# A change to a kernel

A Trainium2 kernel in raw Bass. Each change is traced through the code before it is run; then its result is given, and at the end why.

## The inputs

The reference program's inputs, by name, type and shape:

~~~text
x: float32 [16, 256, 256]
ctx_1024: float32 [16, 256, 256]
L0_xattn_igate_kernel: float32 [768, 8]
L0_xattn_igate_bias: float32 [8]
L0_xattn_fgate_kernel: float32 [768, 8]
L0_xattn_fgate_bias: float32 [8]
L0_xattn_outnorm_weight: float32 [8, 32]
L0_ffn_w12: float32 [8, 1024, 256]
L0_ffn_w3: float32 [8, 256, 512]
L0_ffn_gate_w: float32 [8, 256]
~~~

## The kernel

This version passes the check below. Parts that the changes do not touch are left out, as marked.

~~~python
from contextlib import ExitStack
import numpy as np
import concourse.bass as bass
from concourse import mybir
ALU = mybir.AluOpType
ACT = mybir.ActivationFunctionType
AX = mybir.AxisListType
F32 = mybir.dt.float32
F32R = mybir.dt.float32r
BF16 = mybir.dt.bfloat16
F16 = mybir.dt.float16
I32 = mybir.dt.int32
U32 = mybir.dt.uint32
P = 128
B, S, E = 16, 256, 256
NH, DH = 8, 32
NE, HID = 8, 512
TOPK = 2
NC = S // P
# ... lines 20 to 24 left out
N = B * S
NT = N // P
TILES = (N * TOPK + NE * (P - 1)) // P
LANES = TILES + TILES % 2
ROWS = N + 2 * P
ROW = E + NE
KH = HID // P
NX = 4
NI = 8
TURNS = 2
KS = float(DH) ** -0.5
LN_EPS, HEAD_EPS, NORM_EPS = 1e-5, 1e-6, 1e-6
PARTS = 3
# ... lines 38 to 43 stand in the diff
AHEAD = slice(P - LEAD * NH, P)
REST = slice(0, P - LEAD * NH)
PIECES = NE * NK * 2
KEPT = PIECES - B
def wait(eng, sem, value):
    if isinstance(value, int) and value <= 0:
        return
    eng.wait_ge(sem, value)
class Steps:
    def __init__(self, eng, sem, base):
        self.eng, self.sem, self.base, self.n = eng, sem, base, 0
    def then(self, ins):
# ... lines 56 to 62 stand in the diff
    table = nc.dram_tensor("token_table", (ROWS, ROW), F32).ap()
    x_t = x.rearrange("(b c p) e -> b p c e", c=NC, p=P)
    ctx_t = ctx.rearrange("(b c p) e -> b p c e", c=NC, p=P)
    ctxv_t = ctxv.rearrange("(b c p) e -> b p c e", c=NC, p=P)
    ctxT_t = ctxT.rearrange("(k p) (b s) -> b p k s", p=P, s=S)
    out_t = out[0:N, :].rearrange("(b c p) e -> b p c e", c=NC, p=P)
    table_t = table[0:N, 0:E].rearrange("(b c p) e -> b p c e", c=NC, p=P)
    with ExitStack() as stack:
        def sb(name, shape, dt=F32, on=None):
            return (on or stack).enter_context(nc.sbuf_tensor(name, shape, dt))
        def sem(name):
            return stack.enter_context(nc.semaphore(name))
        weighs = stack.enter_context(nc.psum_tensor("weighs", [P, 2, 512], F32))
# ... lines 76 to 78 left out
        w12h = sb("w12h", [P, NE, NK, 2 * HID], F32R)
        w12l = sb("w12l", [P, NE, NK, 2 * HID], F32R)
# ... lines 81 to 84 left out
        scores = sb("scores", [P, NT, NE])
        etab = sb("etab", [P, TILES], I32)
        clear = sb("clear", [P, TILES], I32)
        index = sb("index", [P, TILES], U32)
# ... lines 89 to 113 left out
        zrow = sb("zrow", [P, ROW], on=a)
# ... lines 115 to 123 left out
        KN = [sb(f"kn{i}", [P, E], on=m) for i in range(2)]
        AUG = [sb(f"aug{i}", [P, NC, NH, DV], on=m) for i in range(2)]
        VW = [sb(f"vw{i}", [P, NH, DV], on=m) for i in range(2)]
        D, C = (sb(n, [P, 2, HG * P], on=m) for n in ("d", "c"))
        X = [sb(f"x3_{i}", [P, NC, NH, DH], on=m) for i in range(2)]
        TOT = [sb(f"tot{i}", [P, NC * NH, DV], on=m) for i in range(2)]
        X2N = [sb(f"x2n{i}", [P, NC, E], on=m) for i in range(2)]
        X2T = sb("x2t", [P, NC * NK, P], on=m)
        wabs, wden, least, mu, var, z, lnz, sc = (
            sb(n, [P, NC * NH], on=m) for n in ("wabs", "wden", "least", "mu", "var", "z_", "lnz", "sc"))
        st3 = sb("st3", [P, NC, 6], on=m)
        mv3 = sb("mv3", [P, NC, 2], on=m)
# ... lines 136 to 138 left out
        m.close()
        a.close()
# ... lines 141 to 170 stand in the diff
        HD = [sb(f"hd{i}", [P, HID], on=f) for i in range(2)]
        HTH = [sb(f"hth{i}", [P, KH, P], F32R, on=f) for i in range(2)]
        HTL = [sb(f"htl{i}", [P, KH, P], F32R, on=f) for i in range(2)]
        W3H = [sb(f"w3h{i}", [P, KH * E], F32R, on=f) for i in range(2)]
        W3L = [sb(f"w3l{i}", [P, KH * E], F32R, on=f) for i in range(2)]
        MINUS = [t[:, n * HID:(n + 1) * HID] for t in W3H + W3L for n in range(2)]
        YS = [sb(f"ys{i}", [P, E], on=f) for i in range(2)]
        PC = [sb(f"pc{i}", [P, 1], on=f) for i in range(NX)]
        f.close()
        def sems(*names):
            return tuple(sem(n) for n in names)
        def two(name):
            return [sem(f"{name}_{i}") for i in range(2)]
        consts_in, zero_rows, zero_out = sems("consts_in", "zero_rows", "zero_out")
        dve_carrier, pool_carrier = sems("dve_carrier", "pool_carrier")
        gate_out = two("gate_out")
        x1_in, ct1_in = ([sem(f"{n}_{i}") for i in range(4)] for n in ("x1_in", "ct1_in"))
        ln1_steps, ln1_log, ln1_rstd, q_ready, eps_set = sems(
            "ln1_steps", "ln1_log", "ln1_rstd", "q_ready", "eps_set")
        qT_psum, qT_ready, gates_psum, gates_ready, gc_ready = sems(
            "qT_psum", "qT_ready", "gates_psum", "gates_ready", "gc_ready")
        pair_in, pair_dve, pair_act, m_parts, g_parts, g_there, g_rest, parts_out = sems(
            "pair_in", "pair_dve", "pair_act", "m_parts", "g_parts", "g_there", "g_rest", "parts_out")
        abs_ready, log_ready, g_ready, dcol_ready, cols_psum, cols_ready, fm_ready = sems(
            "abs_ready", "log_ready", "g_ready", "dcol_ready", "cols_psum", "cols_ready", "fm_ready")
        wst_in, raw_in, added = two("wst_in"), two("raw_in"), two("added")
        late_in = sems(*(f"late_in_{n}" for n in range(KEPT // 2)))
        w_hi, w_lo, dcol_zero, minus_hi, late_lo = sems("w_hi", "w_lo", "dcol_zero", "minus_hi", "late_lo")
        minus_ready = sem("minus_ready")
        in3, inv3, inx, x_out, row_out = two("in3"), two("inv3"), two("inx"), two("x_out"), two("row_out")
        zeroed, late_consts, y_done, tail_steps = sems("zeroed", "late_consts", "y_done", "tail_steps")
        e_ready, d_ready, s_ready, c_ready = sems("e_ready", "d_ready", "s_ready", "c_ready")
        vw_ready, kv_psum, kvb_ready, pv_group, inter_ready = sems(
            "vw_ready", "kv_psum", "kvb_ready", "pv_group", "inter_ready")
        o0_taken, o1_taken, post_steps, cen_ready, sq_ready = sems(
            "o0_taken", "o1_taken", "post_steps", "cen_ready", "sq_ready")
        z_ready, z_log, nb_ready, sc_ready, mix_steps, x2_ready = sems(
            "z_ready", "z_log", "nb_ready", "sc_ready", "mix_steps", "x2_ready")
        late_steps, var3_log, rstd3, x2n_ready = sems("late_steps", "var3_log", "rstd3", "x2n_ready")
        x2t_psum, x2t_ready, score_psum, score_ready = sems(
            "x2t_psum", "x2t_ready", "score_psum", "score_ready")
        w3_in = two("w3_in")
        r_steps, r_diff, r_exp, r_ones, r_counts, probs_ready, probs_out = sems(
            "r_steps", "r_diff", "r_exp", "r_ones", "r_counts", "probs_ready", "probs_out")
        hots_ready, inverted, tables, codes_in = sems("hots_ready", "inverted", "tables", "codes_in")
# ... lines 216 to 222 stand in the diff
            "ht_psum", "hth_ready", "htl_ready", "y_psum", "ys_ready", "pc_ready")
        w3h_ready, w3l_ready = sems("w3h_ready", "w3l_ready")
# ... lines 225 to 232 left out
        def has(b, back):
            return not isinstance(b, int) or 0 <= b - back < B
        def expert_tiles(eng, step):
            for j in range(NX):
                step(j, j)
            with eng.Fori(1, TILES // NX) as it:
                for x in range(NX):
                    step(it * NX + x, x)
            for x in range(NX):
                step(TILES // NX * NX + x, x)
# ... lines 243 to 254 left out
        def three_parts(eng, ops, src, rows_, counter, base_, lo, hi):
            for q in range(lo, hi):
                from_ = src[rows_, :] if q == 0 else rest[rows_, 0, q - 1, :]
                ops.tensor_copy(parts[rows_, 0, q, :], from_).then_inc(counter, 1)
# ... lines 259 to 265 left out
        def _(sp):
            sp.dma_start(X1[0], x_t[0]).then_inc(x1_in[0], 16)
            sp.dma_start(id_f[:], ident).then_inc(consts_in, 16)
            for dst, src in ((gq, gkq), (gk, gkk), (gv, gkv)):
                sp.dma_start(dst[:], src.rearrange("p (k g) -> p k g", k=NK)).then_inc(consts_in, 16)
            sp.dma_start(X1[1], x_t[1]).then_inc(x1_in[1], 16)
            def later_constants():
                for dst, src in ((ib, ibias), (fb, fbias), (io, iota)):
                    sp.dma_start(dst[:], src).then_inc(late_consts, 16)
                sp.dma_start(gate_w[:], gateT.rearrange("p (k g) -> p k g", k=NK)).then_inc(late_consts, 16)
                sp.dma_start(tri[:], trib.rearrange("p (a q) -> p a q", a=2)).then_inc(late_consts, 16)
                sp.dma_start(onwb[:], onw.rearrange("p (h d) -> p h d", h=NH)).then_inc(late_consts, 16)
                sp.wait_ge(zero_rows, 1)
                for at in (N, N + P):
                    sp.dma_start(table[at:at + P, :], zrow[:]).then_inc(zero_out, 16)
                    sp.dma_start(out[at:at + P, :], zrow[:, 0:E]).then_inc(zero_out, 16)
# ... lines 282 to 301 left out
            def load_gates(b, i):
# ... lines 303 to 305 left out
                sp.dma_start(RM[i][0:PARTS, :, :],
                             negM_dram[:, bass.ds(b * NH, NH), :]).then_inc(in3[i], 16)
# ... lines 308 to 331 left out
            def step(b, i):
# ... lines 333 to 337 left out
                if has(b, 2):
                    sp.wait_ge(s_ready, 2 * NG * (b - 1))
                    sp.dma_start(kept(flat_l, b - 2).rearrange("p k s -> p (k s)"),
                                 w12T[:, bass.ds((b - 2 + KEPT) * HID, HID)]).then_inc(raw_in[i], 16)
                if has(b, 2):
                    wait(sp, x_out[i], 8 * (b - 2 - i))
                    sp.dma_start(X[i][:].rearrange("p c h d -> p c (h d)"), x_t[b - 2]).then_inc(inx[i], 16)
# ... lines 345 to 347 left out
                if isinstance(b, int) and b == LEAD - 2:
                    pair_rows(1)
                if isinstance(b, int) and b == LEAD - 1:
                    sp.wait_ge(parts_out, 32 * (1 + PARTS))
                    sp.wait_ge(zero_out, 64)
            def load_late(n):
                at = (KEPT // 2 + n) * HID
                sp.dma_start(room(flat_l, KEPT // 2 + n, HID), w12T[:, at:at + HID]).then_inc(late_in[n], 16)
            for b in range(B + 3):
                step(b, b % 2)
                if b in (B, B + 1):
                    for n in range(4 * (b - B), 4 * (b - B) + 4):
# ... lines 360 to 372 stand in the diff
                sp.dma_start(W3[i][:], w3T[:, bass.ds(e * (KH * E), KH * E)]).then_inc(w3_in[i], 16)
            def order(j, o):
                at = sp.value_load(clear[0:1, bass.ds(j, 1)], min_val=16, max_val=16 * TILES)
                sp.wait_ge(y_added[1 - o], at)
                sp.sem_inc(may_add, 1)
            sp.wait_ge(etab_ready, 1)
            for i in range(2):
# ... lines 380 to 385 stand in the diff
                if j == 0:
                    sp.sem_inc(may_add, 1)
# ... lines 388 to 392 left out
            with sp.Fori(2, (TILES - 2) // 2) as it:
# ... lines 394 to 396 left out
            for j in range((TILES - 2) // 2 * 2, TILES):
                if j + 2 < TILES:
# ... lines 399 to 401 left out
        def _(act):
# ... lines 403 to 406 left out
            def high(piece, src, count, arrived):
                act.wait_ge(arrived, count)
                nc.scalar.copy(flat_h[:, bass.ds(piece * HID, HID)], src).then_inc(w_hi, 1)
            def stage1(b, x):
# ... lines 411 to 414 left out
                if has(b, 1):
                    a_ = b - 1
                    act.wait_ge(qT_psum, a_ + 1)
                    nc.scalar.copy(kept(flat_h, a_).rearrange("p k s -> p (k s)"), bank[o][:]).then_inc(qT_ready, 1)
                if has(b, 2):
# ... lines 420 to 422 left out
                    nc.scalar.copy(GS1[i][:], bank[2 + i][0:2 * NH, 0:S]).then_inc(gates_ready, 1)
# ... lines 424 to 438 left out
            def gate_parts(part, lo, hi):
                rows_ = (AHEAD, REST)[part]
                for q in range(lo, hi):
                    act.wait_ge(g_rest, PARTS * part + q + 1)
                    src = g[rows_, :] if q == 0 else rest[rows_, 1, q - 1, :]
                    nc.scalar.copy(parts[rows_, 1, q, :], src).then_inc(g_parts, 1)
            def decays(part):
# ... lines 446 to 449 left out
                nc.scalar.activation(dcol[rows_, 1, :], negM[rows_, P:S], ACT.Exp, bias=M[rows_, P - 1:P])
                nc.scalar.activation(dcol[rows_, 2:4, :].rearrange("p a s -> p (a s)"), mx[rows_, :], ACT.Exp,
                                     scale=-1.0).then_inc(dcol_ready, 1)
            nc.scalar.preload_act_table_set("natural_log_exp_and_others")
            act.wait_ge(eps_set, 1)
            for b in range(B + 3):
                stage1(b, b % 4)
                if b == 9:
                    act.wait_ge(late_consts, 16 * N_LATE)
                    forget(0)
# ... lines 460 to 473 left out
            def step(b, i):
# ... lines 475 to 480 left out
                if has(b, 0):
                    act.wait_ge(kv_psum, b + 1)
                    wait(act, inter_ready, b - 1)
                    for j in range(HG):
                        lo, hi = j * DH, (j + 1) * DH
                        kv = bank[6][lo:hi, 0:NG * HG * DV].rearrange("p (n j d) -> p n j d", n=NG, j=HG)
                        nc.scalar.mul(KVB[i][lo:hi, :, j, :], kv[:, :, j, :], KS).then_inc(kvb_ready, 1)
                if has(b, 3):
                    act.wait_ge(x2t_psum, b - 2)
                    wait(act, score_psum, b - 3)
                    nc.scalar.copy(X2T[:].rearrange("p k s -> p (k s)"), bank[7][:]).then_inc(x2t_ready, 1)
                if has(b, 0):
                    weights(b, 1)
                if isinstance(b, int) and b == 0:
                    forget(1)
                if has(b, 1):
                    act.wait_ge(cen_ready, b)
                    wait(act, row_out[o], 8 * (b - 1 - o))
                    wait(act, x2t_psum, b - 2)
                    nc.scalar.activation(X2N[o][:].rearrange("p c (h d) -> p (c h) d", h=NH),
                                         TOT[o][:, :, 0:DH], ACT.Square).then_inc(sq_ready, 1)
                if has(b, 2):
                    act.wait_ge(late_steps, 2 * NC * (b - 1))
                    power(rs3[:], lnv3[:], mv3[:, :, 1], 0, var3_log, b - 1, rstd3)
                if has(b + 1, 0):
                    weights(b + 1, 0)
# ... lines 507 to 509 left out
                    act.wait_ge(z_log, b)
                    wait(act, y_done, b - 1)
                    nc.scalar.activation(sc[:], lnz[:], ACT.Exp, scale=-0.5).then_inc(sc_ready, 1)
                if has(b, 2):
                    act.wait_ge(nb_ready, b - 1)
                    for c in range(NC):
                        ins = nc.scalar.activation(X2N[i][:, c, :], X[i][:, c].rearrange("p h d -> p (h d)"),
                                                   ACT.Identity, bias=nb3[:, c:c + 1], scale=rs3[:, c:c + 1])
                    ins.then_inc(x2n_ready, 1)
                if isinstance(b, int) and b == 1:
                    gate_parts(1, 0, 2)
                    decays(1)
                    gate_parts(1, 2, 3)
# ... lines 523 to 531 left out
                if has(b, 2):
                    act.wait_ge(x2n_ready, b - 1)
                    act.dma_start(out_t[b - 2], X[i][:].rearrange("p c h d -> p c (h d)")).then_inc(x_out[i], 16)
                    act.dma_start(table_t[b - 2], X2N[i][:]).then_inc(row_out[i], 16)
# ... lines 536 to 543 left out
            nc.scalar.activation(ex[:], first[:], ACT.Exp).then_inc(r_exp, 1)
            def expert(j, x):
                i, o = x % 2, 1 - x % 2
                up, ahead, down = stages(j)
                if up:
                    act.wait_ge(up_ready, 2 * j + 1)
                    wait(act, hd_ready, j - 1)
                    nc.scalar.activation(SG[i][:], bank[2 * i][:], ACT.Silu).then_inc(sg_ready, 1)
                if down:
                    act.wait_ge(ht_psum, j)
                    wait(act, y_psum, j - 2)
                    nc.scalar.copy(HTH[o][:].rearrange("p k s -> p (k s)"), bank[5][:]).then_inc(hth_ready, 1)
                if ahead:
                    act.wait_ge(xt_psum, j + 2)
                    wait(act, up_ready, 2 * j)
                    nc.scalar.copy(XH[o][:].rearrange("p k s -> p (k s)"), bank[4][:, 0:E]).then_inc(xh_ready, 1)
                if up:
# ... lines 561 to 580 stand in the diff
            v = nc.vector
            v.memset(zeros, 0.0).then_inc(pair_dve, 1)
            v.memset(eps[:, 0:1], LN_EPS)
            v.memset(eps[:, 1:2], HEAD_EPS).then_inc(eps_set, 1)
            v.memset(zrow[:], 0.0).then_inc(zero_rows, 1)
            v.memset(dcol, 0.0).then_inc(dcol_zero, 1)
            dve.wait_ge(consts_in, 16 * N_CONST)
            v.tensor_tensor(gc[:], gk[:], gv[:], ALU.add).then_inc(gc_ready, 1)
            def statistics(counter, b, rows_, st_, mv_):
                for c in range(NC):
                    v.bn_stats(st_[:, c, :], rows_[:, c]).then_inc(counter, 1)
# ... lines 592 to 623 left out
            def maxima(part):
# ... lines 625 to 629 left out
                v.tensor_tensor(mx[rows_, :], cs[rows_, :], M[rows_, :], ALU.add).then_inc(g_ready, 1)
                assert st.n == K2, st.n
            def columns(part, from_):
# ... lines 633 to 637 left out
                v.tensor_scalar(cols[:, 2:4, lo:hi], at[:, 2:4], NORM_EPS, LARGEST,
                                ALU.add, ALU.min).then_inc(cols_ready, 1)
# ... lines 640 to 653 left out
            def te(t):
                return t[:].rearrange("p (t e) -> p t e", e=NE)
# ... lines 656 to 674 left out
            def step(b, i):
                pb, lb, o = b - 1, b - 2, 1 - i
# ... lines 677 to 680 left out
                def combine(c):
                    for r_ in range(2):
# ... lines 683 to 686 left out
                        v.scalar_tensor_tensor(C[:, r_, :], dots[:, r_, :], KS, D[:, r_, :],
                                               ALU.mult, ALU.mult).then_inc(c_ready, 1)
                if isinstance(b, int) and b == B + 1:
# ... lines 690 to 698 left out
                    v.tensor_tensor(rows_, rows_, last_vals, ALU.add).then_inc(x2_ready, 1)
                if post:
                    dve.wait_ge(inter_ready, b)
                    dve.wait_ge(pv_group, NC * b)
                    wait(dve, x2_ready, pb - 1)
# ... lines 704 to 706 left out
                    v.tensor_tensor(tot_[:, NH:, :], tot_[:, NH:, :],
                                    bank[5][:, 0:NH * DV].rearrange("p (h d) -> p h d", h=NH),
                                    ALU.add).then_inc(o1_taken, 1)
# ... lines 710 to 713 left out
                if post:
# ... lines 715 to 719 left out
                    v.scalar_tensor_tensor(wden[:].rearrange("p (c h) -> p c h", c=NC),
                                           wabs[:].rearrange("p (c h) -> p c h", c=NC), NORM_EPS,
                                           cols[:, 2:4, bass.ds(pb * NH, NH)], ALU.add, ALU.max)
                    st.then(v.scalar_tensor_tensor(vals, heads(mu), -1.0 / DH, vals, ALU.mult, ALU.add))
                    dve.sem_inc(cen_ready, 1)
                    st.then(v.scalar_tensor_tensor(least[:], wden[:], HEAD_EPS, wden[:], ALU.mult, ALU.mult))
                if late:
                    dve.wait_ge(x2_ready, lb + 1)
                    statistics(late_steps, lb, X[i][:].rearrange("p c h d -> p c (h d)"), st3, mv3)
                if has(b, 0):
                    combine(1)
                if isinstance(b, int) and b == 0:
                    preactivation(1)
                    maxima(1)
                if post:
                    dve.wait_ge(sq_ready, b)
                    st.then(v.tensor_reduce(var[:], X2N[o][:].rearrange("p c (h d) -> p (c h) d", h=NH), AX.X, ALU.add))
                    v.scalar_tensor_tensor(z[:], var[:], 1.0 / DH, least[:], ALU.mult, ALU.add).then_inc(z_ready, 1)
                    assert st.n == K3, st.n
                if late:
                    dve.wait_ge(rstd3, lb + 1)
                    v.scalar_tensor_tensor(nb3[:], mv3[:, :, 0], -1.0, rs3[:], ALU.mult, ALU.mult).then_inc(nb_ready, 1)
                if isinstance(b, int) and b == 1:
                    three_parts(dve, v, negM, REST, m_parts, 2 * PARTS - 1, 0, PARTS)
                if isinstance(b, int) and b == B + 2:
# ... lines 745 to 747 left out
                if has(b, 3):
                    dve.wait_ge(score_psum, b - 2)
                    v.tensor_copy(scores[:, bass.ds((b - 3) * NC, NC), :],
                                  bank[6][:, NH * DV:NH * DV + NC * NE].rearrange("p (c e) -> p c e", c=NC)
# ... lines 752 to 754 left out
            def over_all(t):
                return t[:].unsqueeze(2).broadcast_to([P, NT, NE])
            def probabilities():
                dve.wait_ge(r_exp, 1)
# ... lines 759 to 767 stand in the diff
            def tile_turns():
                dve.wait_ge(past_psum, 1)
                dve.wait_ge(etab_ready, 1)
                st.then(v.tensor_copy(count[0:1, :], bank[3][0:1, 0:TILES]))
                st.then(v.tensor_tensor(turns[0:1, 1:], count[0:1, 1:], count[0:1, 0:TILES - 1], ALU.not_equal))
                st.then(v.memset(clear[0:1, 0:1], 16))
                dve.wait_ge(slot_consts, 32)
                v.scalar_tensor_tensor(clear[0:1, 1:], turns[0:1, 1:], 16.0, floor16[0:1, 1:],
                                       ALU.mult, ALU.add).then_inc(clear_ready, 1)
            v.memset(zer[:], 0.0)
            dve.wait_ge(score_ready, B)
            top2(EARLY, NT)
            v.tensor_tensor(abf[:], oh1[:], oh2[:], ALU.add).then_inc(r_ones, 1)
            v.tensor_tensor(first[:], m2[:], m1[:], ALU.subtract).then_inc(r_diff, 1)
            dve.wait_ge(r_counts, 1)
            rank = bank[0][:, 0:SCN]
            tot = bank[0][:, SCN:2 * SCN]
            for e in range(NE):
                ins = v.tensor_tensor_scan(te(cum)[:, :, e], tot.rearrange("p (t e) -> p t e", e=NE)[:, :, e], zer[:],
                                           0.0, ALU.add, ALU.add)
            st.then(ins)
            st.then(v.tensor_scalar(nei[:], te(cum)[:, NT - 1, :], float(P - 1), None, ALU.add))
            st.then(v.tensor_scalar(neb[:], nei[:], 7, None, ALU.arith_shift_right))
            st.then(v.tensor_copy(nef[:], neb[:]))
            st.then(v.memset(base[:, 0:1], 0.0))
            st.then(v.tensor_tensor_scan(base[:, 1:], nef[:], zer[:, 0:NE], 0.0, ALU.add, ALU.add))
            st.then(v.tensor_tensor(slotS[:], cum[:], tot, ALU.subtract))
# ... lines 795 to 822 stand in the diff
            token = bank[1][:, 0:TILES]
            st.then(v.scalar_tensor_tensor(fil[:], token, 0.0, spare[:], ALU.is_equal, ALU.mult))
# ... lines 825 to 830 stand in the diff
                v.tensor_tensor(XL[i][:].rearrange("p k s -> p (k s)"), bank[4][:, 0:E],
                                XH[i][:].bitcast(F32).rearrange("p k s -> p (k s)"),
                                ALU.subtract).then_inc(xl_ready, 1)
            def expert(j, x):
                i, o = x % 2, 1 - x % 2
                up, ahead, down = stages(j)
                if down:
                    dve.wait_ge(hth_ready, j)
                    wait(dve, y_psum, j - 2)
                    v.tensor_tensor(HTL[o][:].rearrange("p k s -> p (k s)"), bank[5][:],
                                    HTH[o][:].bitcast(F32).rearrange("p k s -> p (k s)"),
                                    ALU.subtract).then_inc(htl_ready, 1)
                if up:
                    dve.wait_ge(sg_ready, j + 1)
                    dve.wait_ge(up_ready, 2 * (j + 1))
                    wait(dve, ht_psum, j - 1)
                    v.tensor_tensor(HD[i][:], SG[i][:], bank[2 * i + 1][:], ALU.mult).then_inc(hd_ready, 1)
                if ahead:
                    low(j + 1, 1 - i)
                if down:
                    dve.wait_ge(y_psum, j)
                    dve.wait_ge(pc_ready, j)
                    wait(dve, y_added[o], 8 * (j - 1 - o))
                    v.tensor_scalar(YS[o][:], bank[6][:, 0:E], PC[(x - 1) % NX][:, 0:1], None, ALU.mult).then_inc(ys_ready, 1)
                if up:
                    dve.wait_ge(w3h_ready, j + 1)
                    wait(dve, y_psum, j - 1)
                    v.tensor_tensor(W3L[i][:], W3[i][:], W3H[i][:].bitcast(F32), ALU.subtract).then_inc(w3l_ready, 1)
# ... lines 859 to 862 left out
        def _(pool):
# ... lines 864 to 868 left out
            def load_w(piece, i, count):
                wait(pool, w_lo, count)
                pool.sem_inc(pool_carrier, 1)
                q.dma_start(wst[i][:], w12T[:, bass.ds(piece * HID, HID)]).then_inc(wst_in[i], 16)
# ... lines 873 to 905 left out
            def weighted(b, i):
                pool.wait_ge(inv3[i], loaded(b, i, LOADSV))
                wait(pool, kv_psum, b - 1)
                q.tensor_tensor(VW[i][:], AUG[i][:, 0],
                                cols[:, 0, bass.ds(b * NH, NH)].unsqueeze(2).broadcast_to([P, NH, DV]),
                                ALU.mult).then_inc(vw_ready, 1)
            def step(b, i):
                pb, o = b - 2, 1 - i
                if has(b, 2) and not (isinstance(b, int) and b == B + 1):
                    parts_ = [TOT[i][:, c * NH:(c + 1) * NH, 0:DH] for c in range(NC)]
                    pool.wait_ge(sc_ready, pb + 1)
                    for c in range(NC):
                        ins = q.tensor_tensor(parts_[c], parts_[c], sc[:, c * NH:(c + 1) * NH].unsqueeze(2)
                                              .broadcast_to([P, NH, DH]), ALU.mult).then_inc(mix_steps, 1)
                    for c in range(NC):
                        pool.wait_ge(mix_steps, 2 * NC * pb + c + 1)
                        if c == NC - 1:
                            pool.sem_inc(y_done, 1)
                        q.tensor_tensor(parts_[c], parts_[c], onwb[:], ALU.mult).then_inc(mix_steps, 1)
                    pool.wait_ge(inx[i], 8 * (pb - i) + 16)
                    for c in range(NC):
                        pool.wait_ge(mix_steps, 2 * NC * pb + NC + c + 1)
                        ins = q.tensor_tensor(X[i][:, c], X[i][:, c], parts_[c], ALU.add)
                    ins.then_inc(x2_ready, 1)
                if has(b, 3):
                    pool.wait_ge(minus_ready, b - 2)
                    q.dma_start(flat_l[:, bass.ds((b - 3 + KEPT) * HID, HID)], minus[o][:],
                                accum_op=ALU.add).then_inc(added[o], 16)
# ... lines 934 to 942 left out
            for n in range(KEPT // 2):
                pool.wait_ge(minus_hi, n + 1)
                q.dma_start(flat_l[:, (W1 + n) * HID:(W1 + n + 1) * HID], MINUS[n].bitcast(F32), accum_op=ALU.add).then_inc(late_lo, 16)
            def gather(j):
                x = j % NX
                wait(pool, xt_psum, j - NX + 1)
                wait(pool, pc_ready, j - NX + 1)
                q.indirect_dma_start(out=XG[x][:], out_offset=None, in_=table,
                                     in_offset=bass.IndirectOffsetOnAxis(ap=index[:, j:j + 1], axis=0)
                                     ).then_inc(xg_in[x], 16)
            def add(j):
                o = j % 2
                pool.wait_ge(ys_ready, j + 1)
                pool.wait_ge(may_add, j + 1)
# ... lines 957 to 969 stand in the diff
                if j >= 1:
                    add(j - 1)
            for o in range(2):
                pool.wait_ge(y_added[o], 16 * ((TILES + 1 - o) // 2))
        @block.tensor
        def _(pe):
            mm = nc.tensor.matmul
            pe.wait_ge(consts_in, 16 * N_CONST)
# ... lines 978 to 1037 left out
            def values(b, i, c):
# ... lines 1039 to 1044 left out
                for h in range(NH):
# ... lines 1046 to 1048 left out
                    from_ = (hg * 2 + j % 2) * P
# ... lines 1050 to 1052 left out
            def step(b, i):
# ... lines 1054 to 1063 left out
                if late:
                    pe.wait_ge(x2n_ready, b - 2)
                    pe.wait_ge(o1_taken, min(b, B) if isinstance(b, int) else b)
# ... lines 1067 to 1087 left out
                if late:
                    pe.wait_ge(x2t_ready, b - 2)
                    wait(pe, score_ready, b - 3)
                    pe.wait_ge(kvb_ready, min(HG * (b + 1), HG * B) if isinstance(b, int) else HG * (b + 1))
# ... lines 1092 to 1108 left out
            mm(bank[0][:, SCN:2 * SCN], tri[:, 1, :], abf[:], start=True, stop=True).then_inc(r_counts, 1)
# ... lines 1110 to 1119 left out
            def rows(j, x):
                pe.wait_ge(xg_in[x], (16 // NX) * (j - x) + 16)
# ... lines 1122 to 1125 left out
            def expert(j, x):
                i, o = x % 2, 1 - x % 2
                up, ahead, down = stages(j)
                def half_up(half):
                    acc = bank[2 * i + half][:]
                    for k in range(NK):
                        wh = w12h[:, bass.ds(e, 1), k, half * HID:(half + 1) * HID].rearrange("p a h -> p (a h)")
                        wl = w12l[:, bass.ds(e, 1), k, half * HID:(half + 1) * HID].rearrange("p a h -> p (a h)")
                        mm(acc, XH[i][:, k, :], wl, start=(k == 0), stop=False)
                        mm(acc, XL[i][:, k, :], wh, start=False, stop=False)
                        ins = mm(acc, XH[i][:, k, :], wh, start=False, stop=(k == NK - 1))
                    ins.then_inc(up_ready, 1)
                if up:
                    e = pe.value_load(etab[0:1, bass.ds(j, 1)], min_val=0, max_val=NE - 1)
                    pe.wait_ge(xl_ready, j + 1)
                    wait(pe, hd_ready, j - 1)
                    half_up(0)
                if down:
                    pe.wait_ge(hd_ready, j)
                    wait(pe, htl_ready, j - 1)
                    for k in range(KH):
                        ins = nc.tensor.transpose(bank[5][:, k * P:(k + 1) * P], HD[o][:, k * P:(k + 1) * P], id_f[:])
                    ins.then_inc(ht_psum, 1)
                if up:
                    half_up(1)
                if ahead:
                    rows(j + 1, (x + 1) % NX)
                if down:
                    acc = bank[6][:, 0:E]
                    pe.wait_ge(hth_ready, j)
                    pe.wait_ge(w3l_ready, j)
                    wait(pe, ys_ready, j - 1)
                    for k in range(KH):
                        mm(acc, HTH[o][:, k, :], W3L[o][:, k * E:(k + 1) * E], start=(k == 0), stop=False)
                        mm(acc, HTH[o][:, k, :], W3H[o][:, k * E:(k + 1) * E], start=False, stop=False)
                    pe.wait_ge(htl_ready, j)
                    for k in range(KH):
                        ins = mm(acc, HTL[o][:, k, :], W3H[o][:, k * E:(k + 1) * E], start=False, stop=(k == KH - 1))
                    ins.then_inc(y_psum, 1)
# ... lines 1165 to 1171 left out
            for i in range(2):
                pe.wait_ge(added[i], 16 * (B // 2))
# ... lines 1174 to 1180 stand in the diff
    import ml_dtypes
    import concourse.bacc as bacc
    from concourse.bass_utils import run_bass_kernel_spmd as run
    bf = ml_dtypes.bfloat16
    a = {k: np.asarray(v) for k, v in dict(
        x=x, ctx=ctx_1024, ik=L0_xattn_igate_kernel, ib=L0_xattn_igate_bias, fk=L0_xattn_fgate_kernel,
        fb=L0_xattn_fgate_bias, onw=L0_xattn_outnorm_weight, w12=L0_ffn_w12, w3=L0_ffn_w3,
        gate=L0_ffn_gate_w).items()}
    ctx2 = a["ctx"].reshape(N, E)
    gk = np.concatenate([a["ik"], a["fk"]], axis=1).reshape(3, NK, P, 2 * NH).transpose(0, 2, 1, 3).reshape(3, P, -1)
    p, q = np.arange(P)[:, None], np.arange(P)[None, :]
    token = p + P * np.arange(NT)[None, :]
    key, row = np.arange(S) % P, np.arange(HALF)[:, None]
    lgc = np.ones((MROWS, 2, S), np.float32)
    lgc[GROWS:MROWS - 1] = np.stack([key[None] == row, key[None] == row + HALF], axis=1)
    lgc[MROWS - 1] = np.stack([key >= HALF, np.zeros(S)])
    rmc = np.full((MROWS, NH, S), MASKED, np.float32)
    rmc[PARTS:GROWS] = np.tile(np.eye(NH)[:, :, None], (PARTS, 1, S))
    rmc[GROWS:MROWS - 1] = np.where(row > np.arange(S) % HALF, MASKED, 0.0)[:, None]
    ins = {
        "x": a["x"].reshape(N, E),
        "ctx": ctx2,
        "ctxv": np.concatenate([ctx2.reshape(N, NH, DH), np.ones((N, NH, 1), np.float32)], axis=2).reshape(N, NH * DV),
        "ctxT": ctx2.T,
        "gkq": gk[0], "gkk": gk[1], "gkv": gk[2],
        "ibias": np.tile(a["ib"], B)[:, None],
        "fbias": np.tile(a["fb"], B)[:, None],
        "onw": np.broadcast_to(a["onw"].reshape(1, E), (P, E)),
        "w12T": a["w12"].transpose(2, 0, 1).reshape(NK, P, NE, 2 * HID).transpose(1, 2, 0, 3).reshape(P, -1),
        "w3T": a["w3"].transpose(2, 0, 1).reshape(KH, P, NE, E).transpose(1, 2, 0, 3).reshape(P, -1),
        "gateT": np.concatenate([a["gate"].T.reshape(NK, P, NE).transpose(1, 0, 2),
                                 np.zeros((P, NK, WIDE * DV - NE), np.float32)], axis=2).reshape(P, -1),
        "ident": np.eye(P, dtype=np.float32),
        "lgc": lgc.reshape(MROWS, -1).astype(bf),
        "rmc": rmc.reshape(MROWS, -1).astype(bf),
# ... lines 1216 to 1221 stand in the diff
        "spares": (N + 1 + P * (np.arange(TILES) % 2)[None, :] + p).astype(np.float32),
    }
    nc = bacc.Bacc("TRN2", target_bir_lowering=False, num_devices=1)
    arrays, args = {}, []
    for name, v in ins.items():
        arrays["in_" + name] = np.ascontiguousarray(v)
        args.append(nc.dram_tensor("in_" + name, v.shape, mybir.dt.from_np(v.dtype), kind="ExternalInput").ap())
    args.append(nc.dram_tensor("out_rows", _OUT, F32, kind="ExternalOutput").ap())
    build(nc, *args)
    r = run(nc, [arrays], core_ids=[0])
    return r.results[0]["out_rows"][0:N].reshape(B, S, E)
~~~

## The check

Each version is built for the chip and then run in the instruction-level simulator with its race detector on. The run must end, and the outputs must be finite and agree with the reference within bounds. A version can fail by a data race, a semaphore race, a deadlock, NaN or inf, wrong values, a read of memory that it has not written, or a refusal by the build. The simulator fills memory that was never written with NaN and refuses most reads of bytes that still belong to an earlier tile. The race detector takes semaphore waits and drains, with what follows from them, as order. Queue order serves between TensorE's matmuls and transposes, except in the row-tile case below; on another engine it does not order a compute instruction's write after an earlier compute instruction's read, whatever the distance. It also counts as data races, when nothing orders them, two engines on one PSUM bank and 32-partition quadrant, reads included; two matmuls from different row tiles of one tiling mode into one bank and quadrant; and two Pool instructions in which different Q7 cores both read or both write the same 16 partitions, the cores being counted from each operand's start partition. A wait on an engine's compute instruction covers its earlier compute instructions. Most reads of SBUF or PSUM bytes last written under another tensor's name are refused, padding included.

## Change 1, to the kernel above

~~~diff
--- before.py
+++ after.py
@@ -38,6 +38,7 @@
 MASKED = -1e30
 LARGEST = 1e12
 HALF = P // 2
+ROOM = (1 << 14) - P
 GROWS = PARTS * (NH + 1)
 MROWS = GROWS + HALF + 1
 LEAD = 4
@@ -56,7 +57,7 @@
         ins.then_inc(self.sem, 1)
         self.n += 1
         self.eng.wait_ge(self.sem, self.base + self.n)
-def build(nc, x, ctx, ctxv, ctxT, gkq, gkk, gkv, ibias, fbias, onw, w12T, w3T, gateT, ident, lgc, rmc, trib, iota, lanes, codes, places, floors, spares, out):
+def build(nc, x, ctx, ctxv, ctxT, gkq, gkk, gkv, ibias, fbias, onw, w12T, w3T, gateT, ident, lgc, rmc, trib, iota, lanes, tens, codes, places, floors, spares, out):
     gate_dram = nc.dram_tensor("gate_scratch", (B, 2 * NH, S), F32).ap()
     negM_dram = nc.dram_tensor("negM_scratch", (PARTS, B * NH, S), BF16).ap()
     g_dram = nc.dram_tensor("g_scratch", (B, PARTS, NH, S), BF16).ap()
@@ -141,30 +142,36 @@
         early.close()
         f = ExitStack()
         W3 = [sb(f"w3_{i}", [P, KH * E], on=f) for i in range(2)]
+        SCN = NT * NE
+        chosen = sb("chosen", [P, TOPK * SCN], on=f)
+        ex, den2, p1, p2 = (sb(n, [P, NT], on=f) for n in ("ex", "den2", "p1", "p2"))
+        pa, pb, pw = (sb(n, [P, SCN], on=f) for n in ("pa", "pb", "pw"))
         r = ExitStack()
-        SCN = NT * NE
         def rt(name, w, dt=F32):
             return sb(name, [P, w], dt, on=r)
-        m1, m2, first, ex, den2, p1, p2, zer = (
-            rt(n, NT) for n in ("m1", "m2", "first", "ex", "den2", "p1", "p2", "zer"))
-        ta, tb, oh1, oh2, s2, pw, cum, slotS = (
-            rt(n, SCN) for n in ("ta", "tb", "oh1", "oh2", "s2", "pw", "cum", "slotS"))
+        m1, m2, first, zer = (rt(n, NT) for n in ("m1", "m2", "first", "zer"))
+        ta, tb, s2, cum, slotS = (rt(n, SCN) for n in ("ta", "tb", "s2", "cum", "slotS"))
+        both = rt("both", TOPK * SCN)
+        oh1, oh2 = (chosen[:, k * SCN:(k + 1) * SCN] for k in range(TOPK))
         abf = rt("abf", SCN, BF16)
-        slot = rt("slot", TOPK * NT)
-        j16, p16 = (rt(n, TOPK * NT, BF16) for n in ("j16", "p16"))
-        sloti, sj, sp_ = (rt(n, TOPK * NT, I32) for n in ("sloti", "sj", "sp_"))
+        slot, sloti = rt("slot", TOPK * NT), rt("sloti", TOPK * NT, I32)
+        place_turn = sb("place_turn", [P, 2, TOPK * NT], I32, on=r)
+        pj16 = sb("pj16", [P, 2, TOPK * NT], BF16, on=r)
+        p16, j16 = pj16[:, 0], pj16[:, 1]
         nef, base = rt("nef", NE), rt("base", NE + 1)
         nei, neb = rt("nei", NE, I32), rt("neb", NE, I32)
         OHP = [sb(f"ohp{i}", [P, P, NI], F16, on=r) for i in range(TURNS)]
         OHN = [sb(f"ohn{i}", [P, LANES, NI], F16, on=r) for i in range(TURNS)]
         SAME = [sb(f"same{i}", [P, LANES, NI], F16, on=r) for i in range(TURNS)]
         lane16, code = sb("lane16", [P, P, NI], BF16, on=r), rt("code", TOPK * NT, F16)
+        tile16 = sb("tile16", [P, LANES, NI], BF16, on=r)
         place, ge, past = rt("place", 1), rt("ge", NE - 1), rt("past", 1)
         wrap = rt("wrap", TILES)
         fil, count, turns = rt("fil", TILES), rt("count", TILES), rt("turns", TILES)
         floor16, spare = rt("floor16", TILES), rt("spare", TILES)
         r.close()
         XG = [sb(f"xg{i}", [P, ROW], on=f) for i in range(NX)]
+        XP = [sb(f"xp{i}", [P, ROW], on=f) for i in range(NX - 1)]
         XH = [sb(f"xh{i}", [P, NK, P], F32R, on=f) for i in range(2)]
         XL = [sb(f"xl{i}", [P, NK, P], F32R, on=f) for i in range(2)]
         SG = [sb(f"sg{i}", [P, HID], on=f) for i in range(2)]
@@ -216,7 +223,7 @@
         same_ready, past_ready, past_psum, etab_ready = sems("same_ready", "past_ready", "past_psum", "etab_ready")
         clear_ready, may_add, slot_consts, mask_rows = sems("clear_ready", "may_add", "slot_consts", "mask_rows")
         y_added = two("y_added")
-        xg_in = [sem(f"xg_in_{i}") for i in range(NX)]
+        xg_in, xp_in = [sem(f"xg_in_{i}") for i in range(NX)], sem("xp_in")
         xt_psum, xh_ready, xl_ready, up_ready, sg_ready, hd_ready = sems(
             "xt_psum", "xh_ready", "xl_ready", "up_ready", "sg_ready", "hd_ready")
         ht_psum, hth_ready, htl_ready, y_psum, ys_ready, pc_ready = sems(
@@ -360,13 +367,11 @@
                         load_late(n)
             sp.wait_ge(pv_group, NC * B)
             sp.dma_start(lane16[:], lanes.rearrange("p (q m) -> p q m", m=NI)).then_inc(codes_in, 16)
+            sp.dma_start(tile16[:], tens.rearrange("p (q m) -> p q m", m=NI)).then_inc(codes_in, 16)
             sp.dma_start(code[:], codes).then_inc(codes_in, 16)
             sp.dma_start(place[:], places).then_inc(codes_in, 16)
             sp.dma_start(floor16[:], floors).then_inc(slot_consts, 16)
             sp.dma_start(spare[:], spares).then_inc(slot_consts, 16)
-            sp.wait_ge(probs_ready, 1)
-            sp.dma_start(table[0:N, E:ROW].rearrange("(t p) e -> p t e", p=P),
-                         pw[:].rearrange("p (t e) -> p t e", e=NE)).then_inc(probs_out, 16)
             def load_w3(j, i):
                 wait(sp, w3l_ready, j - 1)
                 e = sp.value_load(etab[0:1, bass.ds(j, 1)], min_val=0, max_val=NE - 1)
@@ -380,6 +385,9 @@
                 sp.wait_ge(added[i], 16 * (B // 2))
             load_w3(0, 0)
             load_w3(1, 1)
+            sp.wait_ge(probs_ready, 1)
+            sp.dma_start(table[0:N, E:ROW].rearrange("(t p) e -> p t e", p=P),
+                         pw[:].rearrange("p (t e) -> p t e", e=NE)).then_inc(probs_out, 16)
             sp.wait_ge(clear_ready, 1)
             for j in range(4):
                 load_w3(j + 2, j % 2)
@@ -561,20 +569,26 @@
                     act.wait_ge(w3_in[i], 8 * (j - i) + 16)
                     wait(act, y_psum, j - 1)
                     nc.scalar.copy(W3H[i][:], W3[i][:]).then_inc(w3h_ready, 1)
+                if isinstance(j, int) and j == 0:
+                    weigh(0, 0)
                 if ahead:
                     weigh(j + 1, (x + 1) % NX)
             def weigh(j, x):
-                act.wait_ge(xg_in[x], (16 // NX) * (j - x) + 16)
+                if isinstance(j, int) and j < NX - 1:
+                    act.wait_ge(xp_in, 16 * (NX - 1))
+                    from_ = XP[x]
+                else:
+                    act.wait_ge(xg_in[x], (16 // NX) * (j - x) + 16)
+                    from_ = XG[x]
                 wait(act, ys_ready, j - NX + 1)
                 e = act.value_load(etab[0:1, bass.ds(j, 1)], min_val=0, max_val=NE - 1)
-                nc.scalar.copy(PC[x][:], XG[x][:, bass.ds(e + E, 1)]).then_inc(pc_ready, 1)
+                nc.scalar.copy(PC[x][:], from_[:, bass.ds(e + E, 1)]).then_inc(pc_ready, 1)
             act.wait_ge(past_psum, 1)
             nc.scalar.copy(etab[0:1, :], bank[3][0:1, 0:TILES]).then_inc(etab_ready, 1)
             act.wait_ge(etab_ready, 1)
             act.wait_ge(tables, 1)
             act.wait_ge(xt_psum, 1)
             nc.scalar.copy(XH[0][:].rearrange("p k s -> p (k s)"), bank[4][:, 0:E]).then_inc(xh_ready, 1)
-            weigh(0, 0)
             expert_tiles(act, expert)
         @block.vector
         def _(dve):
@@ -759,9 +773,9 @@
                 st.then(v.tensor_scalar(den2[:], ex[:], 1.0, None, ALU.add))
                 st.then(v.reciprocal(p1[:], den2[:]))
                 st.then(v.tensor_tensor(p2[:], ex[:], p1[:], ALU.mult))
-                st.then(v.tensor_tensor(te(ta), te(oh1), over_all(p1), ALU.mult))
-                st.then(v.tensor_tensor(te(tb), te(oh2), over_all(p2), ALU.mult))
-                v.tensor_tensor(pw[:], ta[:], tb[:], ALU.add).then_inc(probs_ready, 1)
+                st.then(v.tensor_tensor(te(pa), te(oh1), over_all(p1), ALU.mult))
+                st.then(v.tensor_tensor(te(pb), te(oh2), over_all(p2), ALU.mult))
+                v.tensor_tensor(pw[:], pa[:], pb[:], ALU.add).then_inc(probs_ready, 1)
             def tile_experts():
                 st.then(v.tensor_scalar(ge[:], base[:, 1:NE], place[:, 0:1], None, ALU.is_le))
                 v.tensor_reduce(past[:], ge[:], AX.X, ALU.add).then_inc(past_ready, 1)
@@ -795,28 +809,27 @@
             st.then(v.tensor_tensor(slotS[:], slotS[:], rank, ALU.add))
             st.then(v.scalar_tensor_tensor(te(slotS), base[:, 0:NE].unsqueeze(1).broadcast_to([P, NT, NE]), float(P),
                                            te(slotS), ALU.mult, ALU.add))
-            for k, oh in enumerate((oh1, oh2)):
-                st.then(v.tensor_tensor(ta[:], oh[:], slotS[:], ALU.mult))
-                st.then(v.tensor_reduce(slot[:].rearrange("p (t k) -> p t k", k=TOPK)[:, :, k], te(ta), AX.X, ALU.add))
+            st.then(v.tensor_tensor(both[:].rearrange("p (k n) -> p k n", k=TOPK),
+                                    chosen[:].rearrange("p (k n) -> p k n", k=TOPK),
+                                    slotS[:].unsqueeze(1).broadcast_to([P, TOPK, SCN]), ALU.mult))
+            st.then(v.tensor_reduce(slot[:].rearrange("p (t k) -> p k t", k=TOPK),
+                                    both[:].rearrange("p (k t e) -> p k t e", k=TOPK, e=NE), AX.X, ALU.add))
             st.then(v.tensor_copy(sloti[:], slot[:]))
-            v.tensor_scalar(sj[:], sloti[:], 7, None, ALU.arith_shift_right)
-            st.then(v.tensor_scalar(sp_[:], sloti[:], P - 1, None, ALU.bitwise_and))
-            v.tensor_copy(j16[:], sj[:])
-            st.then(v.tensor_copy(p16[:], sp_[:]))
+            v.tensor_scalar(place_turn[:, 0], sloti[:], P - 1, None, ALU.bitwise_and)
+            st.then(v.tensor_scalar(place_turn[:, 1], sloti[:], ROOM, None, ALU.bitwise_and))
+            st.then(v.tensor_copy(pj16[:], place_turn[:]))
             def hots(m):
                 i, cut = m % TURNS, slice(m * NI, (m + 1) * NI)
                 def over(t, n):
                     return t[:, cut].unsqueeze(1).broadcast_to([P, n, NI])
                 wait(dve, inverted, m - TURNS + 1)
-                v.tensor_tensor(SAME[i][:], lane16[:, 0:LANES, :], over(j16, LANES), ALU.is_equal).then_inc(same_ready, 1)
+                v.tensor_tensor(SAME[i][:], tile16[:], over(j16, LANES), ALU.is_equal).then_inc(same_ready, 1)
                 v.tensor_tensor(OHP[i][:], lane16[:], over(p16, P), ALU.is_equal)
                 dve.wait_ge(same_ready, m + 1)
                 v.tensor_tensor(OHN[i][:], SAME[i][:], over(code, LANES), ALU.mult).then_inc(hots_ready, 1)
-            dve.wait_ge(codes_in, 48)
+            dve.wait_ge(codes_in, 64)
             tile_experts()
             for m in range(TOPK * NT // NI):
-                if m == 1:
-                    probabilities()
                 hots(m)
             tile_turns()
             dve.wait_ge(inverted, TOPK * NT // NI)
@@ -825,6 +838,7 @@
             st.then(v.tensor_scalar(wrap[:], token, 0.0, float(N + 1), ALU.is_lt, ALU.mult))
             st.then(v.scalar_tensor_tensor(count[:], token, -1.0, wrap[:], ALU.add, ALU.add))
             v.tensor_tensor(index[:], count[:], fil[:], ALU.add).then_inc(tables, 1)
+            probabilities()
             def low(j, i):
                 dve.wait_ge(xh_ready, j + 1)
                 wait(dve, up_ready, 2 * (j - 1))
@@ -957,13 +971,17 @@
                 q.indirect_dma_start(out=out, out_offset=bass.IndirectOffsetOnAxis(ap=index[:, j:j + 1], axis=0),
                                      in_=YS[o][:], in_offset=None, compute_op=ALU.add).then_inc(y_added[o], 16)
             pool.wait_ge(tables, 1)
-            pool.wait_ge(probs_out, 16)
             for i in range(2):
                 pool.wait_ge(x_out[i], 16 * (B // 2))
                 pool.wait_ge(row_out[i], 16 * (B // 2))
             pool.wait_ge(zero_out, 64)
             for j in range(NX - 1):
                 gather(j)
+            pool.wait_ge(probs_out, 16)
+            for j in range(NX - 1):
+                q.indirect_dma_start(out=XP[j][:], out_offset=None, in_=table,
+                                     in_offset=bass.IndirectOffsetOnAxis(ap=index[:, j:j + 1], axis=0)
+                                     ).then_inc(xp_in, 16)
             for j in range(TILES + 1):
                 if j + NX - 1 < TILES:
                     gather(j + NX - 1)
@@ -1174,7 +1192,8 @@
             pe.wait_ge(late_lo, 16 * (KEPT // 2))
             rows(0, 0)
             busy(6)
-            expert_tiles(pe, expert)
+            for j in range(TILES + 1):
+                expert(j, j % NX)
 _OUT = (ROWS, E)
 def kernel(x, ctx_1024, L0_xattn_igate_kernel, L0_xattn_igate_bias, L0_xattn_fgate_kernel,
            L0_xattn_fgate_bias, L0_xattn_outnorm_weight, L0_ffn_w12, L0_ffn_w3, L0_ffn_gate_w):
@@ -1216,6 +1235,7 @@
         "trib": np.concatenate([p < q, np.ones((P, P))], axis=1).astype(bf),
         "iota": np.broadcast_to(q, (P, P)).astype(np.float32),
         "lanes": np.broadcast_to(np.repeat(np.arange(P), NI), (P, P * NI)).astype(bf),
+        "tens": np.broadcast_to(np.repeat(P * np.arange(LANES), NI), (P, LANES * NI)).astype(bf),
         "codes": np.repeat(np.where(token < N // 2, token + 1, token - N), TOPK, axis=1).astype(np.float16),
         "places": p.astype(np.float32),
         "floors": np.broadcast_to(16 * np.maximum((np.arange(TILES) - 1) // 2, 0), (P, TILES)).astype(np.float32),
~~~

### Trace

1. Hunks in order.
 - `ROOM` is (1<<14)-128 = 16256.
 - `build` takes a new input, `tens`.
 - `chosen`, `ex`, `den2`, `p1`, `p2`, `pa`, `pb`, `pw` move from stack `r` to stack `f`. `both`, `place_turn`, `pj16`, `tile16` and `XP[0..2]` are new.
 - Semaphore `xp_in` is added.
 - SP loads `tile16` (`codes_in` now reaches 64). The DMA of `pw` into `table[0:N, E:ROW]` moves after `load_w3(0,0)` and `load_w3(1,1)`.
 - ACT moves `weigh(0,0)` into `expert(0)`. For j < 3, `weigh` reads `XP`.
 - DVE merges the slot arithmetic, and `probabilities()` moves behind the increment of `tables`.
 - Pool issues three gathers before its wait on `probs_out`, then three more into `XP`.
 - The PE expert loop is unrolled. The host builds `tens`.

2. Slot numbers. N = 4096, NT = 32, TILES = (8192+1016)//128 = 71, LANES = 72. The largest slot is 71*128-1 = 9087, below 16384, so `sloti & 16256` equals 128*tile. Is a multiple of 128 exact in bf16? 128*71 = 9088 has a 7-bit significand, so it is. `tens` is `P * np.arange(LANES)` repeated NI times, and `is_equal` compares like with like. The low part is `& 127`, against `lane16`. This closes.

3. Slot reduction. `both` is (k, n) = (2, 256), `chosen` times broadcast `slotS`. The reduce writes `slot` as "p k t" and reads "p k t e", so the shapes are 2x32 against 2x32x8. Both one-hots were written by `top2` before `r_ones`, and each later step passes through `st.then`. The first `place_turn` write has no increment, but the second has one and its wait covers the earlier one. `pj16` is therefore read after both halves are written.

4. Layout, bytes from the start of `f`. Old: W3 8192, eight NT buffers to 9216, eight SCN buffers to 17408, small ones with padding to 19360, then `OHP` at 19360. New: `chosen` to 10240, four NT buffers to 10752, `pa,pb,pw` to 13824, `m1..zer` to 14336, five SCN buffers to 19456, `both` to 21504, `abf` to 22016, `slot,sloti` to 22528, `place_turn` to 23040, `pj16` to 23296, 132 more and padding to 23456.

5. The old figures in step 4 need a second look: abf ends at 17920, `slot` 18176, `j16,p16` 18432, three I32 buffers 19200, then 132 and padding give 19360. So `OHP` moves by 4096 bytes, and `lane16` with it, from 25988 to 30084. Could `lane16`, loaded after `pv_group`, now lie on a live attention buffer? The contents of `early` and part of `m` are left out, so this cannot be settled.

6. The later part of `f` also moves. `XG` starts at 13824 instead of 8192, and three `XP` of 264*4 = 1056 bytes come in. `W3H` and `W3L`, which hold `MINUS`, move up by 5632+3168 = 8800 bytes. Who touches those bytes late in attention is partly in left-out lines. The whole space total cannot be formed either; `f` ends near 60144 and `w12h`/`w12l` take 131072, against about 208 KiB. Nothing printed shows an overflow.

7. Does a gather into `XG` at 13824..18048 overwrite `first`, which ACT reads for `ex`, now that DVE's wait on `r_exp` comes after `tables`? `tile_turns` runs `dve.wait_ge(etab_ready, 1)`, and ACT's increment of `etab_ready` comes after its Exp. The gathers wait for `tables`, so that read is covered. `probabilities` reads only `chosen`, `ex` and its own buffers in `f`, which `XG` and `XP` do not touch. This closes.

8. `codes_in`: four loads of 16 give 64, and DVE waits for 64. The old three gave 48. It matches.

9. Gathers. Pool waits `tables`, `x_out`, `row_out` and `zero_out` = 64, then runs `for j in range(NX - 1): gather(j)`. Each has `in_=table` with `out=XG[x][:]`, width ROW = 264, so it reads columns 0..263 of the indexed rows. Who writes columns 256..263 of rows 0..4095? `table_t` is `table[0:N, 0:E]`, columns 0..255 only. The zero rows cover N and above. Only SP's `pw` DMA writes `table[0:N, E:ROW]`.

10. Is that write ordered with gathers 0, 1 and 2? SP waits `probs_ready`, which DVE raises after `tables`. Pool waits `probs_out` only after issuing the three gathers, and no SP wait names their completion `xg_in`. The Trainium skill's DMA page says that DMAs are ordered only by waiting on a completion semaphore. So the gather read and the `pw` write of the same DRAM columns are unordered. The removed `pool.wait_ge(probs_out, 16)` was what ordered them.

11. Do the values matter? For j = 0, 1, 2 `weigh` takes the weight from `XP[x]` after `xp_in` reaches 48, and `XP` is gathered after `probs_out`. If `rows` transposes only the first E columns (its lines are left out), the stale columns in `XG` reach no result. The memory accesses still conflict. A gather that runs early also reads DRAM never written in columns 256..263.

12. Later gathers. `gather(3)` onward follow Pool's wait on `probs_out`, so their read is ordered. For x = 0, `gather(4)` waits `xt_psum` 1 and `pc_ready` 1. ACT's `weigh(3)` waits `xg_in[3]` at (16//4)*0+16 = 16. At j = 67, x = 3, the target is 4*64+16 = 272, the 17th gather of that slot. The counts agree.

13. Deadlock. SP's first two W3 loads have no `w3l_ready` wait, then `probs_ready` comes from DVE without needing SP again. ACT at expert 0 waits `up_ready` 1, `xt_psum` 2, `w3_in[0]` 16, then `xp_in` 48. Pool reaches that after `probs_out`. DVE needs `pc_ready` first at j = 1. No cycle.

14. PE loop: the old form covered 0..3, 4..67 and 68..71; the new form covers 0..71, with the same x. Integer j leaves the wait values unchanged.

15. Ranking. The certain fault is the pair of step 10: three gathers read `table[.., E:ROW]` with nothing ordering them against SP's write of those columns, on any schedule. The never-written read of those bytes is a second form of the same fault and depends on the gather running first. Layout aliasing from steps 5 and 6 stays open. The forecast is a data race on `token_table`. The main doubt is whether the check follows the source rows of an indirect gather, as the values themselves may stay right.

Verdict before the run: it fails with a data race (chance of passing: 23 in 100).

### Result

The version produced NaN or inf.

~~~text
NonfiniteError: token_table has 1024 nan elements, 3.0303030303030303% of the runs that the gather moves
~~~

## Trying a fix

Steps 9 to 11 found it. The 3.0303 % is NE/ROW = 8/264, and the 1024 `nan` elements are 128 rows times 8 columns: one early gather into `XG` read `token_table` columns 256..263 before SP's `pw` write. Those columns need a defined value, and that write must follow the three reads.

~~~diff
--- before.py
+++ after.py
@@ -190,4 +190,5 @@
             return [sem(f"{name}_{i}") for i in range(2)]
         consts_in, zero_rows, zero_out = sems("consts_in", "zero_rows", "zero_out")
+        zero_probs = sem("zero_probs")
         dve_carrier, pool_carrier = sems("dve_carrier", "pool_carrier")
         gate_out = two("gate_out")
@@ -284,4 +285,7 @@
                 sp.dma_start(onwb[:], onw.rearrange("p (h d) -> p h d", h=NH)).then_inc(late_consts, 16)
                 sp.wait_ge(zero_rows, 1)
+                sp.dma_start(table[0:N, E:ROW].rearrange("(t p) e -> p t e", p=P),
+                             zrow[:, 0:NT * NE].rearrange("p (t e) -> p t e", e=NE)).then_inc(zero_probs, 16)
+                sp.wait_ge(zero_probs, 16)
                 for at in (N, N + P):
                     sp.dma_start(table[at:at + P, :], zrow[:]).then_inc(zero_out, 16)
@@ -387,4 +391,6 @@
             load_w3(1, 1)
             sp.wait_ge(probs_ready, 1)
+            for x in range(NX - 1):
+                sp.wait_ge(xg_in[x], 16)
             sp.dma_start(table[0:N, E:ROW].rearrange("(t p) e -> p t e", p=P),
                          pw[:].rearrange("p (t e) -> p t e", e=NE)).then_inc(probs_out, 16)
~~~

The zero write lands before SP issues the DMAs that bring `zero_out` to 64, so Pool's gathers follow it. SP then waits for `xg_in[0]` to `xg_in[2]` before writing `pw`. The next increments of those semaphores come after `probs_out`, so there is neither a cycle nor a miscount. `zrow` has 264 columns and 256 are read. One semaphore is added and no SBUF. The open layout questions of steps 5 and 6 are the main risk. Chance of passing: 77 in 100.

The patched version passed the check.

The run confirms that the non-finite report is gone; the patched version was not run on a chip. No run tested the zero write or the `xg_in` waits alone. The patch also adds more order than the gathers need: SP stops at `zero_probs` before its other zero stores. A Pool wait before `gather(0)` would order the gathers after the zero write. But `zrow` lies on stack `a`, whose bytes later tensors may take, so those bytes may be written again only once the zero write is complete. It gives up any overlap of the `pw` store with the three early gathers.

## Why change 1 failed

The deciding rule is the check's: memory that was never written is NaN, and the message shows that a gather moving it is refused, whether or not anything uses the values. Before the change, Pool's `pool.wait_ge(probs_out, 16)` stood ahead of every gather, so each row was complete when it was read.

On a chip the fault looks harmless: `weigh` takes the first three weights from `XP`, and only E columns are copied from `bank[4]`. The lines of `rows` are left out, so this is likely rather than shown. If so, the patch changes no result on a chip: the zero write only gives the checker a defined value, and the `xg_in` waits order accesses to columns whose early copies are not used.

The trace in hindsight. Step 9 found the cause. Step 11 called the result a read of DRAM never written, and step 15 then ranked it below the race as "a second form of the same fault". The assumption was that the race would be reported first. The check states that unwritten memory is NaN, and Pool issues the gathers on `tables` while DVE still has the chain in `probabilities()` to run, so the NaN read was the likely order.

The race of step 10 holds by the code: nothing orders the `pw` write with those gathers. No run reported it. The patched version lacks it, because SP waits for `xg_in[0]` to `xg_in[2]` at 16 first.

Step 5 has a wrong number. After 19360 come `OHP` 4096, `OHN` 2304 and `SAME` 2304 bytes, so `lane16` starts at 28064 and moves to 32160, not from 25988 to 30084. The shift of 4096 stands. Step 1 also misstates the diff: only `ex`, `den2`, `p1`, `p2` and `pw` move from stack `r` to `f`, while `chosen`, `pa` and `pb` are new (`chosen` holds the old `oh1` and `oh2`). The open aliasing worry of steps 5 and 6 was not borne out: the patched version keeps the whole SBUF layout of the change and passed.

To carry over. When a gather of whole rows is moved ahead of the wait for one of the writers of those rows, list the writer of every column it moves, even columns whose values nothing uses. Where the read both misses a write and is unordered with it, weigh the NaN report against the race report by which access is likely to run first.
